# A change to a kernel

A Trainium2 kernel in Tile. Each change is traced through the code before it is run; then its result is given, and at the end why.

## The inputs

From the reference program:

~~~python
kernel_name = 'mk_gnn_preln_d1_gnn_r8_08bc4e'
_drawn_inputs = setup_inputs
def setup_inputs(seed: int=0):
    np.random.seed(seed)
    _w = jnp.asarray
    def _rec_inputs():
        import jax
        import jax.numpy as jnp
        _gk = jax.random.key(seed)
        x = -0.0003713 + 1 * jax.random.normal(jax.random.fold_in(_gk, 1), (12500, 128), jnp.float32)
        _s = jax.random.randint(jax.random.fold_in(_gk, 2), (200000,), 0, 12500, jnp.int32)
        _d = jax.random.randint(jax.random.fold_in(_gk, 3), (200000,), 0, 12500, jnp.int32)
        _loop = jnp.arange(12500, dtype=jnp.int32)
        src = jnp.concatenate([_s, _d, _loop])
        dst = jnp.concatenate([_d, _s, _loop])
        _o = jnp.argsort(dst, stable=True)
        src = src[_o]
        dst = dst[_o]
        edge_attr_48 = -4.21973e-05 + 0.999841 * jax.random.normal(jax.random.fold_in(_gk, 12), (412500, 48), jnp.float32)
        return (x, src, dst, edge_attr_48)
    x, src, dst, edge_attr_48 = _rec_inputs()
    def _L0_gnn_setup():
        import jax, jax.numpy as jnp
        import numpy as np
        N_NODES = 12500
        N_EDGES = 200000
        NODE_DIM = 128
        EDGE_DIM = 48
        GLOBAL_DIM = 64
        N_GRAPHS = 64
        HIDDEN = 256
        key = jax.random.key(seed)
        ks = jax.random.split(key, 9)
        nodes = jax.random.normal(ks[0], (N_NODES, NODE_DIM), dtype=jnp.float32)
        edges = jax.random.normal(ks[1], (N_EDGES, EDGE_DIM), dtype=jnp.float32)
        edge_index = jax.random.randint(ks[2], (2, N_EDGES), 0, N_NODES, dtype=jnp.int64)
        batch = jnp.sort(jax.random.randint(ks[3], (N_NODES,), 0, N_GRAPHS, dtype=jnp.int64))
        graph_globals = jax.random.normal(ks[4], (N_GRAPHS, GLOBAL_DIM), dtype=jnp.float32)
        in_dim = NODE_DIM + EDGE_DIM + GLOBAL_DIM
        s1 = 1.0 / np.sqrt(in_dim)
        s2 = 1.0 / np.sqrt(HIDDEN)
        W1 = jax.random.uniform(ks[5], (in_dim, HIDDEN), minval=-s1, maxval=s1, dtype=jnp.float32)
        b1 = jax.random.uniform(ks[6], (HIDDEN,), minval=-s1, maxval=s1, dtype=jnp.float32)
        W2 = jax.random.uniform(ks[7], (HIDDEN, NODE_DIM), minval=-s2, maxval=s2, dtype=jnp.float32)
        b2 = jax.random.uniform(ks[8], (NODE_DIM,), minval=-s2, maxval=s2, dtype=jnp.float32)
        return {'nodes': nodes, 'edges': edges, 'edge_index': edge_index, 'batch': batch, 'graph_globals': graph_globals, 'W1': W1, 'b1': b1, 'W2': W2, 'b2': b2}
    _L0_gnn_all = _L0_gnn_setup()
    _L0_gnn_in = {k: v for k, v in _L0_gnn_all.items() if k in ('graph_globals', 'W1', 'b1', 'W2', 'b2')}
    del _L0_gnn_all
    return {'x': x, 'src': src, 'dst': dst, 'edge_attr_48': edge_attr_48, 'L0_gnn_graph_globals': _L0_gnn_in['graph_globals'], 'L0_gnn_W1': _L0_gnn_in['W1'], 'L0_gnn_b1': _L0_gnn_in['b1'], 'L0_gnn_W2': _L0_gnn_in['W2'], 'L0_gnn_b2': _L0_gnn_in['b2']}
def setup_inputs(seed=0):
    import zlib
    import numpy as np
    out = dict(_drawn_inputs(seed))
    spreads = {}
    factors = {'L0_gnn_b1': 4.149}
    for name, (base, spread) in spreads.items():
        noise = np.random.default_rng([zlib.crc32(name.encode()), seed]).standard_normal(out[name].shape)
        drawn = base * np.exp(spread * noise) if base else spread * noise
        out[name] = jnp.asarray(drawn.astype(out[name].dtype))
    for name, factor in factors.items():
        out[name] = (out[name] * factor).astype(out[name].dtype)
    return out
~~~

## The kernel

This version passes the check below. Parts that the changes do not touch are left out, as marked.

~~~python
from contextlib import ExitStack
import concourse.bass as bass
import concourse.tile as tile
from concourse import mybir
from concourse.bass import ds
from concourse._compat import with_exitstack
F32 = mybir.dt.float32
I32 = mybir.dt.int32
AF = mybir.ActivationFunctionType
OP = mybir.AluOpType
AX = mybir.AxisListType
DVE = mybir.EngineType.DVE
LANDED = mybir.DependencyInfo(mybir.DependencyClass.Sync, mybir.DependencyReason.DATA)
PSUM = bass.MemoryType.PSUM
P = 128
EPS = 1e-5
@with_exitstack
def kernel_body(
# ... lines 19 to 21 left out
    dst: bass.AP,
    edge_attr: bass.AP,
# ... lines 24 to 27 left out
    b2: bass.AP,
    out: bass.AP,
):
    nc = tc.nc
    N, D = x.shape
    E, DE = edge_attr.shape
    G = graph_globals.shape[1]
    H = W1.shape[1]
# ... lines 36 to 64 stand in the diff
        return max(0, min(N - 1, centre(s) + SLACK))
    blocks = []
    n0 = 0
    if N % (4 * P):
        assert N % (4 * P) % 2 == 0 and N % (4 * P) <= 2 * P
        blocks.append((0, N % (4 * P) // 2, 2))
        n0 = N % (4 * P)
    while n0 < N:
        r = 4 if N - n0 > 4 * P else 2
        blocks.append((n0, P, r))
        n0 += r * P
    NBL = len(blocks)
    ready = [max(s for s in range(NS) if low(s) - BEFORE < a + m * r) for a, m, r in blocks]
    parts = [(0, 4 * CS)]
    while parts[-1][0] + parts[-1][1] < NCH:
        c0 = parts[-1][0] + parts[-1][1]
        parts.append((c0, min(P, NCH - c0)))
    const = ctx.enter_context(tc.tile_pool(name="const", bufs=1))
    rel = const.tile([P, NCH, T], F32)
    relt = const.tile([P, T], F32)
    aggT = const.tile([HI + DE, N + WG], F32)
    at_i = const.tile([1, NSP], I32)
    bad = const.tile([1, 1], I32)
    ident = const.tile([P, P], F32)
# ... lines 89 to 92 left out
    overp = const.tile([P, 1], F32)
    w1h = const.tile([D, H], F32)
    w1a = const.tile([P, H], F32)
    w1u = const.tile([G, H], F32)
    w2 = const.tile([P, NH, D], F32)
    b1_sb = const.tile([P, NH], F32)
    u = const.tile([G, 1], F32)
    b2_sb = const.tile([P, D], F32)
    bias = const.tile([P, NH], F32)
    def load_edges(e, c, n):
# ... lines 103 to 109 stand in the diff
        k = m - m % 16
# ... lines 111 to 117 stand in the diff
        mp = fast.enter_context(tc.tile_pool(name="mlp", bufs=2))
        ps_agg = fast.enter_context(tc.tile_pool(name="ps_agg", bufs=2, space=PSUM))
        ps_p = fast.enter_context(tc.tile_pool(name="ps_p", bufs=2, space=PSUM))
        ps_t = fast.enter_context(tc.tile_pool(name="ps_t", bufs=1, space=PSUM))
# ... lines 122 to 128 stand in the diff
        devc = one.tile([1, NSP], F32)
        pos = one.tile([P, NS, 2], F32)
        wcol = one.tile([P, 2], F32)
        wi = one.tile([P, 1], I32)
        perm = one.tile([P, CH, P // CH], F32)
        quarter = one.tile([P, CH], F32)
        same_c = one.tile([P, CH, W], F32)
        same_h = one.tile([P, P // CH], F32)
        NSB = 3
        sums = [one.tile([P, 2, P], F32, name=f"sums{i}") for i in range(NSB)]
        edges, onehots, places, banks_s, banks_p = ({} for _ in range(5))
        xs, scale, shift, xbs, ht, hids, pos_o, outs, banks, dsts = ({} for _ in range(10))
        def load_dst(i):
            c0, rows = parts[i]
            di = dp.tile([P, CE], I32, name="di")
            now = nc.sync.dma_start(di[:rows], dst[c0 * CE:(c0 + rows) * CE].rearrange("(c e) -> c e", e=CE))
            if i > 1:
                few(now)
            dsts[i] = di
# ... lines 148 to 194 stand in the diff
        def spread_dst(i, h):
            c0, rows = parts[i]
# ... lines 197 to 209 stand in the diff
            c0, rows = parts[i]
            outside(dsts[i][0][:rows], rows, CE, 4 * i)
            n, s0 = rows // CS, c0 // CS
            outside(pos[:, s0:s0 + n].rearrange("p s h -> p (s h)"), P, 2 * n, 4 * i + 2, overp)
        flight = []
        def few(now):
            if len(flight) == FLIGHT:
# ... lines 217 to 226 stand in the diff
                nc.vector.tensor_tensor(
                    oh[:k, a:b], iota[:k, None, :W].to_broadcast([k, b - a, W]),
                    r[:, :, None].to_broadcast([k, b - a, W]), OP.is_equal)
# ... lines 230 to 237 stand in the diff
            else:
# ... lines 239 to 262 stand in the diff
                                    pos[:, s, :, None].to_broadcast([P, 2, WP]), OP.is_equal)
            places[s] = po
# ... lines 265 to 282 stand in the diff
            xv = xt.rearrange("p r d -> p (r d)")[:, :r * D]
            for p0, p1 in by_rows(m):
                now = nc.sync.dma_start(xv[p0:p1], rows_of(x, a + p0 * r, p1 - p0, r))
            if j > 1:
                few(now)
            xs[j] = xt
        def stats(j):
            a, m, r = blocks[j]
            st = mp.tile([P, 4, 6], F32, name="st")
            mv = mp.tile([P, 4, 2], F32, name="mv", bufs=3)
# ... lines 293 to 297 left out
        def root(j):
            a, m, r = blocks[j]
            st, mv = scale[j]
            sc = mp.tile([P, 4], F32, name="sc4", bufs=3)
            nc.scalar.activation(sc[:m, :r], mv[:m, :r, 1], AF.Sqrt, bias=eps[:m])
            scale[j] = sc, mv
        def factors(j):
            a, m, r = blocks[j]
            sc, mv = scale[j]
            sh = mp.tile([P, 4], F32, name="sh4", bufs=3)
            nc.vector.reciprocal(sc[:m, :r], sc[:m, :r])
            nc.vector.scalar_tensor_tensor(sh[:m, :r], mv[:m, :r, 0], -1.0, sc[:m, :r], OP.mult, OP.mult)
            scale[j], shift[j] = sc, sh
        def plus_b2(j):
            a, m, r = blocks[j]
            xb = mp.tile([P, 4, D], F32, name="xb", bufs=4)
            nc.gpsimd.tensor_tensor(xb[:m, :r], xs[j][:m, :r], b2_sb[:m, None, :].to_broadcast([m, r, D]), OP.add)
            xbs[j] = xb
        def normal(j):
            a, m, r = blocks[j]
            xn = mp.tile([P, 4, D], F32, name="xn")
# ... lines 319 to 322 left out
        def turn(j):
            a, m, r = blocks[j]
            pt = ps_t.tile([P, 512], F32, name="pt")
            for q in range(r):
                nc.tensor.transpose(pt[:, q * m:(q + 1) * m], ht[j][:m, q], ident[:m, :m])
            ht[j] = pt
        def keep(j):
            a, m, r = blocks[j]
            hT = mp.tile([P, 4 * P], F32, name="hT")
            nc.scalar.copy(hT[:, :m * r].rearrange("d (p r) -> d r p", r=r),
                           ht[j][:, :m * r].rearrange("d (r p) -> d r p", r=r))
            ht[j] = hT
        def bank_is_shared(j):
            return blocks[j][1] * blocks[j][2] <= 256 and j < NBL - 1
        def bank(j, h):
            n = blocks[j][1] * blocks[j][2]
            small = bank_is_shared(j)
            if h == 0 or not small:
                pool, name = (ps_t, "pt") if j == NBL - 2 else (ps_h, "ph")
                banks[j] = pool.tile([P, 512], F32, name=name)
            return n, small, banks[j][:, 256 * h * small:256 * h * small + n]
        def first_h(j, h):
            n, small, ph = bank(j, h)
            nc.tensor.matmul(ph, w1h[:, h * P:(h + 1) * P], ht[j][:, :n], start=(h == 0 or not small),
                             stop=False, skip_group_check=True)
            hids[j, h] = ph
        def first_a(j):
            a, m, r = blocks[j]
            n = m * r
            for q in range(0, n, 256):
                w = min(256, n - q)
                for h in range(NH):
                    c = BEFORE + a + q
                    k = slice(0, DE) if bank_is_shared(j) else slice(HI * h, HI * h + DE)
                    nc.tensor.matmul(hids[j, h][:, q:q + w], w1a[k, h * P:(h + 1) * P], aggT[k, c:c + w],
                                     start=False, stop=True, skip_group_check=True)
        def relu(j):
            a, m, r = blocks[j]
            hids[j] = mp.tile([P, NH, 4, P], F32, name="hid")
            for h in range(NH):
                to, ph = hids[j][:, h, :r, :m], hids.pop((j, h)).rearrange("h (p r) -> h r p", r=r)
                if h and j >= NBL - 2:
                    nc.vector.tensor_scalar(to, ph, bias[:, h:h + 1], 0.0, OP.add, OP.max)
                else:
                    nc.scalar.activation(to, ph, AF.Relu, bias=bias[:, h:h + 1])
        def second(j, q0):
            a, m, r = blocks[j]
            if q0 == 0:
                pool, name = (ps_p, "pp") if j == NBL - 1 else (ps_o, "po")
                pos_o[j] = pool.tile([P, 512], F32, name=name).rearrange("p (r d) -> p r d", r=4)
            for q in range(q0, q0 + 2):
                for h in range(NH):
                    nc.tensor.matmul(pos_o[j][:m, q], hids[j][:, h, q, :m], w2[:, h], start=(h == 0), stop=(h == NH - 1))
        def result(j):
            a, m, r = blocks[j]
            ot = mp.tile([P, 4, D], F32, name="ot", bufs=3)
            nc.vector.tensor_tensor(ot[:m, :r], pos_o[j][:m, :r], xbs[j][:m, :r], OP.add)
            outs[j] = ot
        def store(j):
            a, m, r = blocks[j]
            ov = outs[j].rearrange("p r d -> p (r d)")[:, :r * D]
            queue = nc.gpsimd if j < NBL - 2 else nc.sync
            for p0, p1 in by_rows(m):
                queue.dma_start(rows_of(out, a + p0 * r, p1 - p0, r), ov[p0:p1])
        def load_weights():
            nc.gpsimd.dma_start(w1h, W1[0:D])
            nc.gpsimd.dma_start(w1a[0:DE], W1[D:D + DE])
            nc.gpsimd.dma_start(w1a[HI:K2], W1[D:D + DE])
            nc.gpsimd.dma_start(w1u, W1[D + DE:D + DE + G])
            with nc.allow_non_contiguous_dma(reason="a few hundred numbers, once"):
                nc.gpsimd.dma_start(b1_sb, b1.rearrange("(a p) -> p a", p=P))
                nc.gpsimd.dma_start(u, graph_globals[0:1].rearrange("a g -> g a"))
            nc.gpsimd.dma_start(w2, W2.rearrange("(a p) d -> p a d", p=P))
            nc.gpsimd.dma_start(b2_sb, b2[None, :].to_broadcast([P, D]))
        def bias_of_globals():
            pv = ps_o.tile([P, 512], F32, name="po")
            for h in range(NH):
                nc.tensor.matmul(pv[:, h:h + 1], w1u[:, h * P:(h + 1) * P], u, start=True, stop=True)
            nc.vector.tensor_tensor(bias, pv[:, :NH], b1_sb, OP.add)
        def deviation():
# ... lines 403 to 425 stand in the diff
        def verdict():
# ... lines 427 to 436 stand in the diff
            nc.vector.memset(perm, 0.0)
            nc.vector.memset(ones, 1.0)
            nc.gpsimd.affine_select(out=ident, in_=ident, compare_op=OP.not_equal, fill=1.0, base=0,
                                    pattern=[[-1, P]], channel_multiplier=1)
            nc.gpsimd.iota(iota, pattern=[[1, P]], base=0, channel_multiplier=0,
                           allow_small_or_imprecise_dtypes=True)
            nc.gpsimd.affine_select(out=perm, in_=perm, compare_op=OP.not_equal, fill=1.0, base=0,
                                    pattern=[[-1, CH], [-CH, P // CH]], channel_multiplier=1)
# ... lines 445 to 451 stand in the diff
                nc.gpsimd.memset(etail, 0.0)
                nc.gpsimd.memset(relt, -1.0)
            def zero(i):
                nc.gpsimd.memset(aggT[:, i * zw:min((i + 1) * zw, aggT.shape[1])], 0.0)
            zero(0)
            nc.vector.memset(eps, EPS)
            nc.vector.memset(over, float(1 - W))
            nc.vector.memset(overp, float(1 - WP))
            nc.vector.memset(chk, 0.0)
            warm = one.tile([P, 1], F32)
            nc.scalar.activation(warm, eps, AF.Sqrt, bias=eps)
            def spare():
                ph = ps_h.tile([P, 512], F32, name="ph")
                nc.tensor.matmul(ph, ones, iota[:, None, :].to_broadcast([P, 4, P]), start=True, stop=True)
# ... lines 466 to 470 left out
            nc.vector.tensor_reduce(quarter, perm, AX.X, OP.add)
            nc.vector.tensor_copy(same_c, quarter[:, :, None].to_broadcast([P, CH, W]))
            nc.vector.tensor_reduce(same_h, perm.rearrange("k c a -> k a c"), AX.X, OP.add)
            nc.vector.tensor_single_scalar(wi, wi, W - 1, OP.bitwise_and)
            nc.vector.tensor_scalar(wcol[:, 0:1], wi, float(SECOND), None, OP.add)
            nc.vector.tensor_copy(wcol[:, 1:2], wi)
            own_and_ref(0)
            for t in sums:
# ... lines 479 to 481 left out
            load_dst(1)
            load_x(0)
# ... lines 484 to 487 left out
            load_x(1)
            for s in range(3, AHEAD):
                load(s, 0)
                load(s, 1)
            onehot(0)
            onehot(1)
            load_weights()
            todo = {}
            def at(k, f, *a):
# ... lines 497 to 520 stand in the diff
            for j in range(NW):
                r = blocks[j][2]
                piece("a", j, 2 * placed(ready[j]) + (4 if j == 0 else 2), 0.27 * r, (first_a, (j,)), (relu, (j,)))
# ... lines 524 to 530 stand in the diff
                at(where["o", j] + 1, store, j)
            where["turn", NBL - 2], where["turn", NBL - 1] = where["turn", NW - 1] + 2, where["turn", NW - 1] + 4
# ... lines 533 to 539 stand in the diff
                at(k - 4, factors, j)
                at(k - 4, plus_b2, j)
                at(k - 2, normal, j)
            at(where["a", 0] - 2, bias_of_globals)
            taken = {where["turn", j] for j in range(NBL)}
            def apart(k, f, *a):
                while k - 1 in taken or k in taken or k + 1 in taken:
                    k -= 1
                taken.add(k)
                at(k, f, *a)
                return k
            at(0, shift_dst, 1)
            at(2, spread_dst, 1, 0)
            at(2, spread_dst, 1, 1)
            at(2, middles, 0)
            at(4, own_and_ref, 1)
            at(6, middles, 1)
            at(10, check_dst, 0)
            at(12, check_dst, 1)
# ... lines 559 to 580 stand in the diff
                at(where["turn", j], keep, j)
            for h in range(NH):
                at(where["turn", x2] + 2, first_h, x1, h)
            assert placed(ready[x1]) < NS
            for s in range(NS):
                now = [p for p in range(NS) if placed(p) == s]
                if s < LATE:
                    for p in now:
                        place(p)
                if s > 0 and s + AHEAD - 1 < NS:
                    load(s + AHEAD - 1, 0)
                    load(s + AHEAD - 1, 1)
                for f, a in todo.pop(2 * s, []):
                    f(*a)
                if s < LATE:
                    for p in now:
                        add(p)
                for f, a in todo.pop(2 * s + 1, []):
                    f(*a)
                if s >= LATE:
                    for p in now:
                        place(p)
                        add(p)
                aggregate(s, 0)
                aggregate(s, 1)
                keep_sums(s)
                if s == 1:
                    place_columns(0)
                if s > 0:
                    place_columns(s)
                if s + EARLY < NS:
                    onehot(s + EARLY)
            first_h(x2, 0)
            first_h(x2, 1)
# ... lines 615 to 629 stand in the diff
    isbad = nc.values_load(bad[0:1, 0:1], min_val=0, max_val=1,
                           skip_runtime_bounds_check_because="clamped to 0..1 on the chip")
    with tc.If(isbad >= 1):
        WA = HI
        BA = 100
        assert N % BA == 0
        with tc.tile_pool(name="any", bufs=1) as ap, tc.tile_pool(
            name="ps_any", bufs=1, space=PSUM
        ) as pp:
            lo_row = ap.tile([1, NCH + 1], I32, name="lo_row")
            hi_row = ap.tile([1, NCH + 1], I32, name="hi_row")
            nc.gpsimd.memset(aggT, 0.0)
            def limits(df, rows, c0):
                sp = ap.tile([P, 2], F32, name="sp")
                nc.vector.tensor_reduce(sp[:rows, 0:1], df, AX.X, OP.min)
                nc.vector.tensor_reduce(sp[:rows, 1:2], df, AX.X, OP.max)
                nc.vector.tensor_scalar(sp[:rows], sp[:rows], 0.0, float(N - 1), OP.max, OP.min)
                for s, row in ((0, lo_row), (1, hi_row)):
                    pr = pp.tile([1, P], F32, name="pr")
                    nc.tensor.transpose(pr[:, :rows], sp[:rows, s:s + 1], ident[:rows, :rows])
                    nc.vector.tensor_copy(row[:, c0:c0 + rows], pr[:, :rows])
                return sp
            for c0 in range(0, NCH, P):
                rows = min(P, NCH - c0)
                di = ap.tile([P, CE], I32, name="di2")
                nc.sync.dma_start(di[:rows], dst[c0 * CE:(c0 + rows) * CE].rearrange("(c e) -> c e", e=CE))
                df = ap.tile([P, CE], F32, name="df2")
                nc.vector.tensor_copy(df[:rows], di[:rows])
                sp = limits(df[:rows], rows, c0)
                nc.vector.tensor_scalar(df[:rows], df[:rows], sp[:rows, 0:1], None, OP.subtract)
                dv = df.rearrange("c (p t) -> c t p", t=T)
                for t in range(T):
                    pt = pp.tile([P, P], F32, name="pt2")
                    nc.tensor.transpose(pt[:, :rows], dv[:rows, t, :], ident[:rows, :rows])
                    nc.scalar.copy(rel[:, c0:c0 + rows, t], pt[:, :rows])
            ta = NCH * CE
            d1 = ap.tile([1, TAIL], I32, name="d1")
            nc.sync.dma_start(d1, dst[None, ta:E])
            f1 = ap.tile([1, TAIL], F32, name="f1")
# ... lines 669 to 677 stand in the diff
                                         skip_runtime_bounds_check_because="clamped to 0..N-1 on the chip")
                          for row in (lo_row, hi_row)]
                r = ap.tile([P, T], F32, name="r")
                nc.vector.tensor_scalar(r[:k], r_view, float(WA), None, OP.add)
                with tc.For_i(lo, hi + 1, WA) as at:
                    at = nc.s_assert_within(at, 0, N - 1, skip_runtime_bounds_check_because="at most hi")
                    nc.vector.tensor_scalar(r[:k], r[:k], float(-WA), None, OP.add)
                    oh = ap.tile([P, T, WA], F32, name="oh2")
                    nc.vector.tensor_tensor(oh[:k], iota[:k, None, :WA].to_broadcast([k, T, WA]),
                                            r[:k, :, None].to_broadcast([k, T, WA]), OP.is_equal)
                    ps = pp.tile([DE, WA], F32, name="ps2")
                    for t in range(T):
                        nc.tensor.matmul(ps, e[:k, t * DE:(t + 1) * DE], oh[:k, t, :],
                                         start=(t == 0), stop=(t == T - 1))
                    to = aggT[:DE, ds(at + BEFORE, WA)]
                    nc.vector.tensor_tensor(to, to, ps, OP.add)
            with tc.For_i(0, NCH, 1) as c:
                e = ap.tile([P, T * DE], F32, name="e2")
# ... lines 696 to 701 stand in the diff
                xt = ap.tile([P, D], F32, name="xt2")
                nc.sync.dma_start(xt[:BA], x[ds(a, BA)])
                st = ap.tile([P, 6], F32, name="st2")
                mv = ap.tile([P, 2], F32, name="mv2")
                sc = ap.tile([P, 1], F32, name="sc2")
                sh = ap.tile([P, 1], F32, name="sh2")
                nc.vector.bn_stats(st[:BA], xt[:BA])
                nc.vector.bn_aggr(mv[:BA], st[:BA])
                nc.scalar.activation(sc[:BA], mv[:BA, 1:2], AF.Sqrt, bias=eps[:BA])
                nc.vector.reciprocal(sc[:BA], sc[:BA])
                nc.vector.scalar_tensor_tensor(sh[:BA], mv[:BA, 0:1], -1.0, sc[:BA], OP.mult, OP.mult)
                xn = ap.tile([P, D], F32, name="xn2")
                nc.scalar.activation(xn[:BA], xt[:BA], AF.Relu, bias=sh[:BA], scale=sc[:BA])
                pt = pp.tile([P, P], F32, name="pt2")
                nc.tensor.transpose(pt[:, :BA], xn[:BA], ident[:BA, :BA])
                hT = ap.tile([P, BA], F32, name="hT2")
                nc.scalar.copy(hT, pt[:, :BA])
                ag = ap.tile([P, BA], F32, name="ag2")
                nc.vector.tensor_copy(ag[:DE], aggT[:DE, ds(a + BEFORE, BA)])
                hid = ap.tile([P, NH, BA], F32, name="hid2")
                for h in range(NH):
                    ph = pp.tile([P, BA], F32, name="ph2")
                    nc.tensor.matmul(ph, w1h[:, h * P:(h + 1) * P], hT, start=True, stop=False)
                    nc.tensor.matmul(ph, w1a[:DE, h * P:(h + 1) * P], ag[:DE], start=False, stop=True)
                    nc.scalar.activation(hid[:, h], ph, AF.Relu, bias=bias[:, h:h + 1])
                po = pp.tile([P, D], F32, name="po2")
                for h in range(NH):
                    nc.tensor.matmul(po[:BA], hid[:, h], w2[:, h], start=(h == 0), stop=(h == NH - 1))
# ... lines 730 to 735 left out
def kernel(**inputs):
# ... lines 737 to 743 left out
    for name in _INS:
        a = _np.ascontiguousarray(inputs[name])
        arrays[f"in_{name}_dram"] = a
        args.append(nc.dram_tensor(f"in_{name}_dram", a.shape, _mybir.dt.from_np(a.dtype), kind="ExternalInput").ap())
    for i, (shape, dtype) in enumerate(_OUTS):
        dt = _mybir.dt.from_np(_np.dtype(dtype))
        args.append(nc.dram_tensor(f"out_{i}_dram", shape, dt, kind="ExternalOutput").ap())
# ... lines 751 to 755 left out
~~~

## The check

Each version is built for the chip and then run in the instruction-level simulator with its race detector on. The run must end, and the outputs must be finite and agree with the reference within bounds. A version can fail by a data race, a semaphore race, a deadlock, NaN or inf, wrong values, a read of memory that it has not written, or a refusal by the build. The simulator fills memory that was never written with NaN and refuses most reads of bytes that still belong to an earlier tile. Tile gives a tile its slot at its first write; tiles of one tag take their slots in the order in which the code first writes them, while other ready work may be reordered; a deadlock over slots is found when the kernel is built.

## Change 1, to the kernel above

~~~diff
--- before.py
+++ after.py
@@ -36,29 +36,30 @@
     NH = H // P
     HI = 64
     K2 = HI + DE
-    T = 6
+    T = 7
     CE = P * T
     W = 32
     CH = P // W
     CS = 2 * CH
     ES = CS * CE
-    BEFORE, SECOND, WP = 118, 102, 116
+    BEFORE = SECOND = 118
+    WP = P
     WG = SECOND + WP
     NCH = E // CE
     NSF = NCH // CS
     TAIL = E - NCH * CE
     NS = NSF + 1
-    assert NCH == NSF * CS + 1 and TAIL % T == 0 and 0 < TAIL
-    TP = TAIL // T
-    PER = 11
+    assert NCH == NSF * CS + CH and 0 < TAIL
+    TT = next(t for t in range(1, T + 1) if TAIL % t == 0 and TAIL // t <= P)
+    TP = TAIL // TT
+    PER = 5
     SPAN = ES * N * PER // E
     EACH = -(-SPAN // PER)
     NSP = -(-NS // PER) * PER
-    HALF = (2 * CH + 1) * CE * N // (2 * E)
-    LAST = (2 * NCH - 1) * CE * N // (2 * E)
+    HALF = CH * CE * N // E
     SLACK = 47
     def centre(s):
-        return SPAN * (s // PER) + EACH * (s % PER) + HALF if s < NSF else LAST
+        return SPAN * (s // PER) + EACH * (s % PER) + HALF
     def low(s):
         return max(0, min(N - 1, centre(s) - SLACK))
     def high(s):
@@ -103,7 +104,7 @@
         return nc.sync.dma_start(
             e[:, :n], edge_attr[c * CE:(c + n) * CE].rearrange("(c p t) d -> p c (t d)", p=P, t=T))
     def load_tail(e):
-        nc.sync.dma_start(e[:TP], edge_attr[NCH * CE:E].rearrange("(p t) d -> p (t d)", t=T))
+        nc.sync.dma_start(e[:TP, :TT * DE], edge_attr[NCH * CE:E].rearrange("(p t) d -> p (t d)", t=TT))
     def rows_of(ap, a, m, r):
         return ap[a:a + m * r].rearrange("(p r) d -> p (r d)", r=r)
     def by_rows(m):
@@ -111,7 +112,7 @@
         return [(0, k)] + ([(k, m)] if k < m else [])
     fast = ExitStack()
     with fast:
-        ep = fast.enter_context(tc.tile_pool(name="edges", bufs=22))
+        ep = fast.enter_context(tc.tile_pool(name="edges", bufs=18))
         ohp = fast.enter_context(tc.tile_pool(name="oh", bufs=3))
         dp = fast.enter_context(tc.tile_pool(name="dst", bufs=2))
         xp = fast.enter_context(tc.tile_pool(name="x", bufs=5))
@@ -122,7 +123,7 @@
         ps_h = fast.enter_context(tc.tile_pool(name="ps_h", bufs=2, space=PSUM))
         ps_o = fast.enter_context(tc.tile_pool(name="ps_o", bufs=1, space=PSUM))
         one = fast.enter_context(tc.tile_pool(name="once", bufs=1))
-        NCK = 4 * len(parts) + 2
+        NCK = 4 * len(parts) + 4
         chk = one.tile([P, NCK + 1], F32)
         cen = one.tile([1, NSP], F32)
         dev = one.tile([1, NSP], F32)
@@ -148,47 +149,46 @@
         def shift_dst(i):
             c0, rows = parts[i]
             di = dsts[i]
-            sub = dp.tile([P, 1], F32, name="sub")
-            mid = dp.tile([P, 1], F32, name="mid")
-            nc.vector.tensor_scalar(sub[:rows], di[:rows, CE // 2:CE // 2 + 1], float(-W // 2), None, OP.add)
+            first = dp.tile([P, 1], F32, name="first")
+            nc.vector.tensor_copy(first[:rows], di[:rows, 0:1])
             df = dp.tile([P, CE], F32, name="df")
-            nc.vector.tensor_scalar(df[:rows], di[:rows], sub[:rows], None, OP.subtract)
-            nc.vector.tensor_scalar(mid[:rows], sub[:rows], float(W // 2), None, OP.add)
-            dsts[i] = df, mid
+            nc.vector.tensor_scalar(df[:rows], di[:rows], first[:rows], None, OP.subtract)
+            dsts[i] = df, first
         def own_and_ref(i):
             n, rows = parts[i][1] // CS, parts[i][1]
-            df, mid = dsts[i]
+            df, first = dsts[i]
+            m = rows // CH
             a = dp.tile([P, P // CH], F32, name="own")
-            nc.vector.tensor_scalar(a[:rows, :2 * n], same_h[:rows, :2 * n], mid[:rows], None, OP.mult)
+            nc.vector.tensor_scalar(a[:rows, :m], same_h[:rows, :m], first[:rows], None, OP.mult)
             b = dp.tile([P, P // CS, 2], F32, name="ref")
             nc.vector.tensor_scalar(
                 b[:rows, :n], perm[:rows, 0].rearrange("k (s h) -> k s h", h=2)[:, :n, 1:2].to_broadcast([rows, n, 2]),
-                mid[:rows], -1.0, OP.mult, OP.mult)
-            dsts[i] = df, mid, a, b
+                first[:rows], -1.0, OP.mult, OP.mult)
+            dsts[i] = df, first, a, b
         def middles(i):
             c0, rows = parts[i]
             n = rows // CS
             s0 = c0 // CS
-            _, mid, a, b = dsts[i]
+            _, first, a, b = dsts[i]
+            m = rows // CH
             pt = ps_t.tile([P, 512], F32, name="pt") if i else ps_o.tile([P, 512], F32, name="po")
-            nc.tensor.matmul(pt[:, :2 * n], same_c[:rows].rearrange("k c w -> k (c w)"), a[:rows, :2 * n],
+            nc.tensor.matmul(pt[:, :m], same_c[:rows].rearrange("k c w -> k (c w)"), a[:rows, :m],
                              start=True, stop=False, skip_group_check=True)
             nc.tensor.matmul(pt[:, :2 * n], ones[:rows], b[:rows, :n].rearrange("k s h -> k (s h)"),
                              start=False, stop=True, skip_group_check=True)
             row = P
-            nc.tensor.matmul(pt[0:1, row:row + n], mid[:rows],
+            nc.tensor.matmul(pt[0:1, row:row + n], first[:rows],
                              perm[:rows, 0].rearrange("k (s h) -> k s h", h=2)[:, :n, 1], start=False, stop=True,
                              skip_group_check=True)
-            m = n
-            if i == len(parts) - 1:
-                nc.tensor.matmul(pt[0:1, row + n:row + n + 1], mid[:rows], perm[:rows, 0, 2 * n:2 * n + 1],
-                                 start=False, stop=True, skip_group_check=True)
-                m = n + 1
             nc.vector.tensor_tensor(pos[:, s0:s0 + n], pt[:, :2 * n].rearrange("p (s h) -> p s h", h=2),
                                     wcol[:, None, :].to_broadcast([P, n, 2]), OP.add)
-            r = slice(s0, s0 + m)
+            if m > 2 * n:
+                nc.vector.tensor_tensor(pos[:, NSF, 0:1], pt[:, 2 * n:m], wcol[:, 0:1], OP.add)
+            put_at(slice(s0, s0 + n), pt[0:1, row:row + n])
+        def put_at(r, nodes):
+            m = r.stop - r.start
             mf = dp.tile([1, P], F32, name="mf")
-            nc.vector.tensor_tensor(dev[:, r], pt[0:1, row:row + m], cen[:, r], OP.subtract)
+            nc.vector.tensor_tensor(dev[:, r], nodes, cen[:, r], OP.subtract)
             nc.vector.tensor_scalar(devc[:, r], dev[:, r], float(-SLACK), float(SLACK), OP.max, OP.min)
             nc.vector.tensor_tensor(mf[:, :m], devc[:, r], cen[:, r], OP.add)
             nc.vector.tensor_scalar(at_i[:, r], mf[:, :m], 0.0, float(N - 1), OP.max, OP.min)
@@ -197,13 +197,14 @@
             dv = dsts[i][0].rearrange("c (p t) -> c t p", t=T)
             pool, name = ((ps_o, "po"), (ps_h, "ph"))[i] if h and i < 2 else (ps_t, "pt")
             pt = pool.tile([P, 512], F32, name=name)
-            for t in range(3):
-                nc.tensor.transpose(pt[:, t * rows:(t + 1) * rows], dv[:rows, 3 * h + t, :], ident[:rows, :rows])
+            t0, n = ((0, 4), (4, T - 4))[h]
+            for t in range(n):
+                nc.tensor.transpose(pt[:, t * rows:(t + 1) * rows], dv[:rows, t0 + t, :], ident[:rows, :rows])
             nc.scalar.copy(
-                rel[:, c0:c0 + rows, 3 * h:3 * h + 3].rearrange("p c t -> p t c"),
-                pt[:, :3 * rows].rearrange("p (t c) -> p t c", t=3))
+                rel[:, c0:c0 + rows, t0:t0 + n].rearrange("p c t -> p t c"),
+                pt[:, :n * rows].rearrange("p (t c) -> p t c", t=n))
         def outside(v, n, m, col, most=over):
-            sc = mp.tile([P, CE], F32, name="sc")
+            sc = mp.tile([P, CE], F32, name="sc", bufs=1)
             nc.scalar.activation(sc[:n, :m], v, AF.Relu, scale=-1.0, accum_out=chk[:n, col:col + 1])
             nc.scalar.activation(sc[:n, :m], v, AF.Relu, bias=most[:n], accum_out=chk[:n, col + 1:col + 2])
         def check_dst(i):
@@ -217,10 +218,13 @@
                 tc.add_manual_dep(now.ins, flight.pop(0).ins.name, LANDED, reason="few loads under way")
             flight.append(now)
         def load(s, h):
-            for c in range(CH * h, CH * (h + 1), 2) if s < NSF else range(2 * h, 2, 2):
+            if s == NSF and h:
+                edges[s].append(etail)
+                return
+            for c in range(CH * h, CH * (h + 1), 2):
                 e = ep.tile([P, 2, T * DE], F32, name="e")
-                few(load_edges(e, s * CS + c, 2 if s < NSF else 1))
-                edges.setdefault(s, []).extend([e[:, 0], e[:, 1] if s < NSF else etail])
+                few(load_edges(e, s * CS + c, 2))
+                edges.setdefault(s, []).extend([e[:, 0], e[:, 1]])
         def onehot(s):
             oh = ohp.tile([P, CS * T, W], F32, name="oh")
             def compare(k, a, b, r):
@@ -230,8 +234,8 @@
             def chunks(a, b):
                 compare(P, a * T, b * T, rel[:, s * CS + a:s * CS + b, :].rearrange("p c t -> p (c t)"))
             if s == NSF:
-                chunks(0, 1)
-                compare(P, T, 2 * T, relt)
+                chunks(0, CH)
+                compare(P, CH * T, CH * T + TT, relt[:, :TT])
             elif s < 2:
                 chunks(0, CH)
                 chunks(CH, CS)
@@ -239,24 +243,21 @@
                 chunks(0, CS)
             onehots[s] = oh
         def aggregate(s, h):
-            whole = s < NSF
+            left = s == NSF and h
             if h == 0:
                 banks_s[s] = ps_agg.tile([P, 512], F32, name="ps")[:, :2 * DE].rearrange("p (h f) -> p h f", h=2)
-                if not whole:
-                    return
             ps, es, oh = banks_s[s], edges[s], onehots[s]
-            for t in range(T):
-                for q in range(CH) if whole else range(2):
-                    c = CH * h + q if whole else q
+            for t in range(TT if left else T):
+                for q in range(1 if left else CH):
+                    c = CH * h + q
                     nc.tensor.matmul(
                         ps[W * q:W * (q + 1), h], oh[:, c * T + t], es[c][:, t * DE:(t + 1) * DE],
-                        start=(t == 0 and (h == 0 or not whole)), stop=(t == T - 1), skip_group_check=True)
+                        start=(t == 0 and h == 0), stop=(t == (TT if left else T) - 1), skip_group_check=True)
         def keep_sums(s):
-            h = slice(0, 2) if s < NSF else slice(1, 2)
-            k = P if s < NSF else 2 * W
-            to = sums[s % NSB].rearrange("p h (u f) -> p h u f", u=2)[:k, h, :, :DE]
             ps = banks_s.pop(s)
-            nc.scalar.copy(to, ps[:k, h, None, :].to_broadcast([k, h.stop - h.start, 2, DE]))
+            for k, h in ((P, slice(0, 2)),) if s < NSF else ((P, slice(0, 1)), (W, slice(1, 2))):
+                to = sums[s % NSB].rearrange("p h (u f) -> p h u f", u=2)[:k, h, :, :DE]
+                nc.scalar.copy(to, ps[:k, h, None, :].to_broadcast([k, h.stop - h.start, 2, DE]))
         def place_columns(s):
             po = ohp.tile([P, 2, WP], F32, name="place")
             nc.vector.tensor_tensor(po, iota[:, None, :WP].to_broadcast([P, 2, WP]),
@@ -265,18 +266,16 @@
         def place(s):
             banks_p[s] = pp = ps_p.tile([P, 512], F32, name="pp")
             po = places.pop(s)
-            whole = s < NSF
-            k = P if whole else 2 * W
-            for h in range(2) if whole else (1,):
+            for h in range(2):
+                k = W if s == NSF and h else P
                 nc.tensor.matmul(pp[:HI + DE, SECOND * h:SECOND * h + WP], sums[s % NSB][:k, h, :HI + DE], po[:k, h],
-                                 start=(h == 0 or not whole), stop=(h == 1), skip_group_check=True)
+                                 start=(h == 0), stop=(h == 1), skip_group_check=True)
         def add(s):
             _, v = nc.values_load_multi_w_load_instructions(
                 at_i[0:1, s:s + 1], engines=[DVE], min_val=low(s), max_val=high(s),
                 skip_runtime_bounds_check_because="clamped to these on the chip")
-            a = 0 if s < NSF else SECOND
-            to = aggT[:, ds(v[0] + a, WG - a)]
-            nc.vector.tensor_tensor(to, to, banks_p.pop(s)[:HI + DE, a:WG], OP.add)
+            to = aggT[:, ds(v[0], WG)]
+            nc.vector.tensor_tensor(to, to, banks_p.pop(s)[:HI + DE, :WG], OP.add)
         def load_x(j):
             a, m, r = blocks[j]
             xt = xp.tile([P, 4, D], F32, name="xt")
@@ -403,23 +402,24 @@
             nc.vector.tensor_tensor(dev[:, :NS], dev[:, :NS], devc[:, :NS], OP.subtract)
             nc.vector.tensor_tensor(devc[:, :NS], dev[:, :NS], dev[:, :NS], OP.mult)
             nc.vector.tensor_reduce(chk[0:1, NCK:NCK + 1], devc[:, :NS], AX.X, OP.max)
-        tail_di = one.tile([P, T], I32)
+        tail_di = one.tile([P, TT], I32)
         tail_md = one.tile([P, 1], I32)
         etail = one.tile([P, T * DE], F32)
         def load_tail_dst():
             ta = NCH * CE
-            at = ta - CE // 2
             load_tail(etail)
-            with nc.allow_non_contiguous_dma(reason="84 numbers, once"):
-                nc.sync.dma_start(tail_di[:TP], dst[ta:E].rearrange("(p t) -> p t", t=T))
-                nc.sync.dma_start(tail_md[:TP], dst[None, at:at + 1].to_broadcast([TP, 1]))
+            with nc.allow_non_contiguous_dma(reason="some hundred numbers, once"):
+                nc.sync.dma_start(tail_di[:TP], dst[ta:E].rearrange("(p t) -> p t", t=TT))
+                nc.sync.dma_start(tail_md, dst[None, ta:ta + 1].to_broadcast([P, 1]))
         def tail_dst():
-            sub = one.tile([P, 1], F32)
-            nc.vector.tensor_scalar(sub[:TP], tail_md[:TP], float(-W // 4), None, OP.add)
-            nc.vector.tensor_scalar(relt[:TP], tail_di[:TP], sub[:TP], None, OP.subtract)
-            outside(relt[:TP], TP, T, 4 * len(parts))
-            nc.vector.tensor_copy(pos[:, NSF], wcol[:, 1:2].to_broadcast([P, 2]))
-            nc.vector.tensor_scalar(pos[W:2 * W, NSF], pos[W:2 * W, NSF], float(W // 4), None, OP.add)
+            first = one.tile([P, 1], F32)
+            nc.vector.tensor_copy(first, tail_md)
+            nc.vector.tensor_scalar(relt[:TP, :TT], tail_di[:TP], first[:TP], None, OP.subtract)
+            outside(relt[:TP, :TT], TP, TT, 4 * len(parts))
+            nc.vector.tensor_scalar(pos[:, NSF, 0:1], pos[:, NSF, 0:1], first, None, OP.subtract)
+            nc.vector.tensor_copy(pos[:, NSF, 1:2], wcol[:, 1:2])
+            outside(pos[:, NSF], P, 2, 4 * len(parts) + 2, overp)
+            put_at(slice(NSF, NS), first[0:1])
         worst = one.tile([P, 1], F32)
         def worst_of_all():
             nc.vector.tensor_reduce(worst, chk, AX.X, OP.max)
@@ -427,10 +427,10 @@
             pv = ps_t.tile([P, 512], F32, name="pt")
             nc.tensor.matmul(pv[0:1, :1], worst, ones[:, 0:1], start=True, stop=True)
             nc.vector.tensor_scalar(bad, pv[0:1, :1], 0.0, 1.0, OP.max, OP.min)
-        AHEAD = 5
+        AHEAD = 4
         EARLY = 2
         FLIGHT = 5
-        LATE = NS - 8
+        LATE = NS - 7
         with tc.manual_schedule():
             load_dst(0)
             nc.vector.memset(ident, 0.0)
@@ -445,7 +445,6 @@
             nc.gpsimd.iota(wi, pattern=[[0, 1]], base=0, channel_multiplier=1)
             nc.gpsimd.iota(cen, pattern=[[SPAN, NSP // PER], [EACH, PER]], base=HALF, channel_multiplier=0,
                            allow_small_or_imprecise_dtypes=True)
-            nc.gpsimd.memset(cen[:, NSF:NS], float(LAST))
             ZN = 16
             zw = -(-aggT.shape[1] // ZN)
             def clear_tail():
@@ -497,24 +496,26 @@
                 todo.setdefault(max(0, k), []).append((f, a))
             def placed(s):
                 return min(s + 2, max(LATE, s + 1))
-            SHARE, LAST_SHARE = 1.05, 1.3
+            SHARE, LAST_SHARE = 1.25, 1.5
             NW = NBL - 2
             where, room = {}, {}
             def piece(name, j, k, us, *fs):
                 k = max(k, piece.last)
-                while room.setdefault(k, (SHARE if k < 2 * NS - 28 else LAST_SHARE) + min(0.5, room.get(k - 1, 0.0))) < us / 2:
+                while room.setdefault(k, (SHARE if k < 2 * NS - 24 else LAST_SHARE) + min(0.5, room.get(k - 1, 0.0))) < us / 2:
                     k += 1
                 room[k] -= us
                 piece.last = where[name, j] = k
                 for f, a in fs:
                     at(k, f, *a)
             piece.last = 0
+            def behind(name, j):
+                return where[name, j] // 2 * 2 + 2
             def turned(j):
                 k = 8 + 3 * j if j < 2 else 2 * placed(ready[j]) - 2
                 piece("turn", j, k, 0.16 * blocks[j][2], (turn, (j,)), (keep, (j,)))
             def hidden_x(j):
                 us = 0.22 * blocks[j][2]
-                piece("h0", j, where["turn", j] + 2, us, (first_h, (j, 0)))
+                piece("h0", j, behind("turn", j), us, (first_h, (j, 0)))
                 piece("h1", j, where["h0", j], us, (first_h, (j, 1)))
             turned(0)
             hidden_x(0)
@@ -524,7 +525,7 @@
                 if j + 1 < NW:
                     turned(j + 1)
                 for q in range(0, r, 2):
-                    piece("o", j, where["a", j] + 2, 0.9, (second, (j, q)))
+                    piece("o", j, behind("a", j), 0.9, (second, (j, q)))
                 if j + 1 < NW:
                     hidden_x(j + 1)
                 at(where["o", j] + 1, result, j)
@@ -533,7 +534,7 @@
             for j in range(NBL):
                 k = where["turn", j]
                 if j > 1:
-                    at(k - 20, load_x, j)
+                    at(k - 17, load_x, j)
                 near = j < 2
                 at(k - (6 if near else 8), stats, j)
                 at(k - (4 if near else 6), root, j)
@@ -559,22 +560,24 @@
             for k in range(1, 10, 2):
                 at(k, spare)
             for i in range(2, len(parts)):
-                need = 2 * (parts[i][0] // CS)
+                need = 2 * (parts[i][0] // CS - (4 if i == len(parts) - 1 else 0))
                 k = apart(need - 4, middles, i)
                 at(k + 2, check_dst, i)
                 k = apart(k - 1, spread_dst, i, 1)
                 k = apart(k - 1, spread_dst, i, 0)
                 at(k - 2, own_and_ref, i)
                 at(k - 4, shift_dst, i)
-                at(k - 16, load_dst, i)
-            at(2 * (NS - 44), clear_tail)
-            at(2 * (NS - 40), load_tail_dst)
-            at(2 * (NS - 20), tail_dst)
-            at(2 * (NS - 10), deviation)
-            at(2 * (NS - 9), worst_of_all)
-            apart(2 * (NS - 7), verdict)
+                at(k - 14, load_dst, i)
+            at(2 * (NS - 38), clear_tail)
+            at(2 * (NS - 34), load_tail_dst)
+            at(2 * (NS - 10), tail_dst)
+            at(2 * (NS - 8), deviation)
+            at(2 * (NS - 7), worst_of_all)
+            apart(2 * (NS - 5), verdict)
             for i in range(1, ZN):
                 at(2 * (min(s for s in range(NS) if high(s) + WG > i * zw) - 2), zero, i)
+            print('W',[f'{n}{j}@{v}' for v,n,j in sorted((v,*k) for k,v in where.items())])
+            print('R',{k:[f.__name__+str(a) for f,a in v] for k,v in sorted(todo.items()) if k<24 or k>124})
             x1, x2 = NBL - 2, NBL - 1
             for j in (x1, x2):
                 at(where["turn", j], turn, j)
@@ -615,15 +618,15 @@
             for k in sorted(todo):
                 for f, a in todo.pop(k):
                     f(*a)
+            place(NS - 1)
+            add(NS - 1)
             first_a(x1)
             relu(x1)
-            place(NS - 1)
-            add(NS - 1)
+            first_a(x2)
+            relu(x2)
             second(x1, 0)
             result(x1)
             store(x1)
-            first_a(x2)
-            relu(x2)
             second(x2, 0)
             result(x2)
             store(x2)
@@ -669,9 +672,10 @@
             nc.vector.tensor_copy(f1, d1)
             sp = limits(f1, 1, NCH)
             nc.vector.tensor_scalar(f1, f1, sp[0:1, 0:1], None, OP.subtract)
-            for t in range(T):
+            nc.vector.memset(relt, -1.0)
+            for t in range(TT):
                 pt = pp.tile([P, P], F32, name="pt2")
-                nc.tensor.transpose(pt[:TP, :1], f1.rearrange("c (p t) -> c t p", t=T)[:, t, :], ident[:1, :1])
+                nc.tensor.transpose(pt[:TP, :1], f1.rearrange("c (p t) -> c t p", t=TT)[:, t, :], ident[:1, :1])
                 nc.scalar.copy(relt[:TP, t:t + 1], pt[:TP, :1])
             def windows(e, r_view, c, k):
                 lo, hi = [nc.values_load(row[0:1, c], min_val=0, max_val=N - 1,
@@ -696,6 +700,7 @@
                 nc.sync.dma_start(e, edge_attr[ds(c * CE, CE)].rearrange("(p t) d -> p (t d)", t=T))
                 windows(e, rel[:, ds(c, 1), :].rearrange("p c t -> p (c t)"), ds(c, 1), P)
             e = ap.tile([P, T * DE], F32, name="e3")
+            nc.vector.memset(e, 0.0)
             load_tail(e)
             windows(e, relt[:TP], slice(NCH, NCH + 1), TP)
             with tc.For_i(0, N, BA) as a:
~~~

### Trace

1. The hunks in order.
- Constants: T=7, CE=896, NCH=412500//896=460, CS=8, NSF=57, NS=58, TAIL=340. TT is the first divisor giving at most 128, so TT=4 and TP=85. BEFORE=SECOND=118, WP=128, WG=246, ES=7168, SPAN=1086, EACH=218, HALF=108, NSP=60.
- `load_tail` takes TT. Pool `edges` goes from 22 to 18 bufs. NCK becomes 24.
- `shift_dst`, `own_and_ref`, `middles` use a chunk's first node; `put_at` is new.
- `spread_dst` splits 4+3. `sc` gets bufs=1.
- `load`, `onehot`, `aggregate`, `keep_sums`, `place`, `add` treat the last step as four chunks plus the tail.
- `tail_dst` fills `pos[:, NSF]`, four chk columns and `at_i[57]`.
- AHEAD=4, LATE=51, new piece shares, `behind`, load offsets, two prints, the final order, and the tail fallback.

2. Do the asserts hold? 57*8+4=460 and 340>0, so yes. `parts` is (0,32), (32,128), (160,128), (288,128), (416,44). The last has n=5, m=11, s0=52.

3. Is `middles` right for m=11? The first matmul starts the bank over columns 0..10 and gives first[4a+q] on partition 32q+w. The `ones` matmul adds minus first[8s+4] on columns 0..9, whose bits are set. The reference row at 128..132 finds clear bits and overwrites. `pos[:, NSF, 0:1]` takes column 10, and `tail_dst` later subtracts the tail's first node. The row order agrees with `perm`, which is 1 where k=4a+c.

4. Is `pos[:, 57]` complete before use? `need` for part 4 is 2*(52-4)=96, so `middles` runs at k<=92. `tail_dst` is at 2*48=96, `deviation` at 100, `worst_of_all` at 102. `onehot(57)` comes at s=55 and `place_columns(57)` at s=57. `load_tail_dst` is at 48, after `clear_tail` at 40. Chk columns reach 23 and the deviation column is 24 of 25 columns.

5. Do the windows fit? Half 0 needs about 109 nodes back against 118, and half 1 at most about 81+31 of 127. A chunk spans about 27 nodes against 32. Half 0's upper end is about -27+31+118=122 of 127. Each leaves roughly four deviations or more, and a miss would enter the fallback. Highest column: 12499+246=12745, within N+WG=12746.

6. Is the place bank fully written and summed? h=0 starts columns 0..127, h=1 writes 118..245 without start. Columns 118..127 accumulate and the rest overwrite, as the Trainium skill's PSUM page states for set and clear bits. `add` reads :246. For s=57 h=1 uses K=32 from `sums[0][:32,1]`, which `keep_sums` writes; the unused columns 48..63 were set when `sums` was prepared, though those lines are partly left out.

7. The last aggregate: es holds four chunks and `etail` at index 4. `oh[:, 28+t]`, t=0..3, is written by `compare(P, 28, 32, relt[:, :4])`. `ps[0:32, 1]` uses start=False after h=0 cleared quadrant 0, so the first write overwrites and the rest add. `relt` rows 85.. are -1 and `etail` is zero there: no NaN enters the matmul.

8. Does `spread_dst` fit a bank? 4*128=512 fp32 is exactly 2 KiB; h=1 writes 3*128 and copies 3. rel columns 0:4 and 4:7 are covered.

9. Could slots deadlock? Edges: `load(s+3)` is issued with steps s..s+3 live, 4 tiles each, 16 of 18. X tiles (5): `normal(j-5)` comes no later than `load_x(j)` if turn(j)-turn(j-5)>=15. Spacing is mostly about 23. The end is tighter.

10. Placing the end pieces by hand. ready[19]=46, placed 48, so a(19)=98. turn(20) target 98 finds room 0.92 and stays. a(20) is 102, turn(21) 102, a(21) 106, turn(22) 106, a(22) 110, turn(23) 110 with room 0.36 against 0.32. Then turn(24)=112, turn(25)=114. `load_x(25)` is at 97 and `normal(20)` at 96. xb: `plus_b2(25)` at 110, `result(21)` at 109. This assumes no backlog from before k=94; capacity 1.25 per half-step over about 4.7 half-steps exceeds the 5.28 of a block.

11. Is ps_h free for `first_h(25)` after the loop? h(23) lands at 113 and a(23) at 114, where room is 1.44, so `relu(23)` is emitted inside s=57 and both `ph` tiles are released. `first_h(24)` at 116 runs after the loop on `pt`, freed by `keep(25)` at 114. Had a(23) slipped to 116 this would be a cycle; at 114 it is not.

12. The new final order: `hid` has 2 bufs for blocks 24 and 25, and `second(23)` at 116 precedes them. `second(24)` takes `po` after `result(23)`; `second(25)` takes the second `pp`. ready[24]=56, placed 57 <58, so the assert holds, and both `first_a` calls follow `add(57)`.

13. SBUF in bytes, change per partition: rel -16, aggT +112, edges 48384-50688=-2304, oh +3072, place +288, dst +1984 (two larger tiles, one scalar tile fewer, twice), sc -2560, etail +192, chk +32, the four NSP rows -256, pos -64. The net is +480. Total: const about 70528 with ident-like lines 89 to 92 taken as two 512-byte and two small tiles, edges 48384, oh pool 24576, dst 15936, x 10240, mlp 34784, once about 7200: 211648. The limit is about 208 KiB, leaving about 1,200. Lines left out could add a little, so a refusal cannot be excluded, but nothing printed exceeds it. PSUM remains 2+2+1+2+1=8 banks.

14. Prints: `where` keys unpack to (v, n, j), and `todo` items are named functions with tuple arguments, so both run. The fallback's relt memset to -1 and e memset to 0 cover columns TT..6.

15. No printed line leads to a fault. The riskiest new access is the last step's `pos[:, NSF]` and `etail` path, closed by `need` moved to 96-4 before `tail_dst` at 96. What remains is the narrow SBUF margin and the tight end of the schedule; a pass is expected.

Verdict before the run: it passes the check (chance of passing: 82 in 100).

### Result

The version read memory that it had not written, or went out of bounds.

~~~text
RuntimeError: Attempt to read data for sbuf tensor worst_127 (id: 42) accessed memory that's uninitialized
~~~

## Trying a fix

The message says that `worst` was read before any write. Only `verdict` reads it, and only `worst_of_all` writes it, so the two ran in the wrong order. `worst_of_all` is fixed at 2*(58-7)=102. `apart` starts `verdict` at 106 and lowers it past every k within one of a turn. Without an entry in `room` for 99, key 100 gets no carry; a recount from block 16 then puts a(20) at 102, turn(21) at 103 and turn(22) at 106. These block 106 down to 102, and `verdict` lands at 101. The change set it off by starting `verdict` only four half-steps after `worst_of_all`. A repair can tie the reduction to the key that `apart` returns, as `check_dst` and `own_and_ref` are tied; fixed keys would depend on the turns again.

~~~diff
--- before.py
+++ after.py
@@ -572,7 +572,7 @@
             at(2 * (NS - 34), load_tail_dst)
             at(2 * (NS - 10), tail_dst)
-            at(2 * (NS - 8), deviation)
-            at(2 * (NS - 7), worst_of_all)
-            apart(2 * (NS - 5), verdict)
+            k = apart(2 * (NS - 5), verdict)
+            at(k - 2, worst_of_all)
+            at(k - 4, deviation)
             for i in range(1, ZN):
                 at(2 * (min(s for s in range(NS) if high(s) + WG > i * zw) - 2), zero, i)
~~~

With `verdict` at 101, `worst_of_all` moves to 99 and `deviation` to 97. Both still follow `tail_dst` at 96 and the last `check_dst` at 94 or earlier, so `dev` and `chk` are complete. No tile or bank is added and `verdict` keeps its place. By the same recount turn(25) is at 115, the last key inside the loop. The remaining risk is a later fault that the stopped run never reached, in the tail or the new final order. Chance of passing: 86 in 100.

The patched version passed the check.

The run confirms the order of writer and reader; the passing result does not print the slots, and the patched version was not run on a chip. The try's "set it off by starting `verdict` only four half-steps after" is false: the old kernel had the same gap, and the moved turns were new. The patch cures the fault and gives up only fixed slots. `tail_dst` stays at 96, so a `verdict` lowered below 100 would put `deviation` before it; `tail_dst` could be tied too.

## Why change 1 failed

The rule comes from the code: `apart` only lowers k, so a nominal gap between a fixed writer and its reader guarantees nothing. Before the change the gap was also four slots, `2 * (NS - 9)` against `2 * (NS - 7)`, and only the places of the taken slots protected these lines. On a chip (not run) `bad` would be computed from leftover bytes, so the fallback would be chosen without regard to the check.

The trace in hindsight. Step 4 went wrong. It lists `tail_dst` at 96, `deviation` at 100 and `worst_of_all` at 102, and ends that chain there. `apart(2 * (NS - 5), verdict)` is never placed, although the same step let `apart` lower `middles` to "k<=92". That the reader stays behind its writer was assumed. Step 15's "No printed line leads to a fault" rests on that and is false.

Step 10 also miscounts: it puts `turn(21)` at 102. The debt from the pieces of block 20 pushes it to 103, and a like debt pushes `turn(23)` from 110 to 111, so blocks 24 and 25 turn at 113 and 115. Its room of 0.92 for `turn(20)` is wrong too: slot 97 holds no piece, so nothing carries over and the room is 0.42. The slip also moves `load_x(25)` to 98, `plus_b2(25)` to 111 and, in step 11, `keep(25)` to 115 and `first_h(24)` to 117, which changes none of those conclusions. With turns at 102 and 106, `apart` would have stopped at a harmless 104; the one-slot slip decides the case. Running `room` through slot 106, then `apart` by hand, would have shown the crossing.

Step 13's fear of a space refusal did not come about, since the failing version reached the simulator and the patched version passed. Its "rel -16" is wrong: `rel` goes from 537 * 6 * 4 = 12888 bytes to 460 * 7 * 4 = 12880, which is 8 bytes less, and none once both are padded to 32. This decides nothing.

To carry over. When a change shifts a hand-made schedule, place every reader whose slot a search may lower (here `apart`) and compare it with its writer's fixed slot. A nominal gap alone proves nothing: derive the writer's slot from the reader's final one, or show that the lowest slot the search can return still lies behind the writer.
